# Group-norm head statistics moved from PE matmuls and PSUM to DVE 32x32 transposes and bn_stats, with the semaphores, waits and mask table reworked to match

A Trainium2 kernel in raw Bass, reviewed for correctness before it was run.

## The reference

~~~python
import numpy as np
import jax
import jax.numpy as jnp
def _softmax(x, axis=-1):
    return jax.nn.softmax(x, axis=axis)
def _gelu(x):
    return jax.nn.gelu(x, approximate=True)
def _silu(x):
    return jax.nn.silu(x)
def _sigmoid(x):
    return jax.nn.sigmoid(x)
def _layernorm(x, axis=-1, eps=1e-05):
    m = jnp.mean(x, axis=axis, keepdims=True)
    v = jnp.var(x, axis=axis, keepdims=True)
    return (x - m) / jnp.sqrt(v + eps)
def _scatter_add(tgt, idx, src, axis=0):
    return tgt.at[idx].add(src)
def _segment_sum(src, seg, n):
    return jax.ops.segment_sum(src, seg, n)
kernel_name = 'mk_seq_preln_d1_jaxref_r4_61c83c'
def setup_inputs(seed: int=0):
    np.random.seed(seed)
    _w = jnp.asarray
    def _L0_attn_setup():
        import jax, jax.numpy as jnp
        import numpy as np
        D_MODEL = 256
        N_HEADS = 16
        D_HEAD = D_MODEL // N_HEADS
        B, T = (2, 512)
        EPS = 1e-05
        key = jax.random.key(seed)
        ks = jax.random.split(key, 5)
        s = 1.0 / np.sqrt(D_MODEL)
        return {'x': jax.random.normal(ks[0], (B, T, D_MODEL), dtype=jnp.float32), 'W_q': jax.random.normal(ks[1], (D_MODEL, D_MODEL), dtype=jnp.float32) * s, 'W_k': jax.random.normal(ks[2], (D_MODEL, D_MODEL), dtype=jnp.float32) * s, 'W_v': jax.random.normal(ks[3], (D_MODEL, D_MODEL), dtype=jnp.float32) * s, 'W_o': jax.random.normal(ks[4], (D_MODEL, D_MODEL), dtype=jnp.float32) * s, 'gn_weight': jnp.ones((D_MODEL,), dtype=jnp.float32), 'gn_bias': jnp.zeros((D_MODEL,), dtype=jnp.float32)}
    _L0_attn_in = _L0_attn_setup()
    def _L0_ffn_setup():
        import jax, jax.numpy as jnp
        import numpy as np
        E = 8
        TOPK = 2
        PRIME = 11
        HASH_OFF = 7919
        N_SHARED = 1
        key = jax.random.key(seed)
        ks = jax.random.split(key, 8)
        B, T, C, Hs, Hr = (4, 2048, 256, 512, 256)
        sc = lambda k, shape, fan: jax.random.normal(k, shape, jnp.float32) * fan ** (-0.5)
        return {'x': jax.random.normal(ks[0], (B, T, C), jnp.float32), 't_emb': jax.random.normal(ks[1], (B, C), jnp.float32), 'sw1': sc(ks[2], (C, Hs), C), 'sb1': jnp.zeros((Hs,), jnp.float32), 'sw3': sc(ks[3], (C, Hs), C), 'sb3': jnp.zeros((Hs,), jnp.float32), 'sw2': sc(ks[4], (Hs, C), Hs), 'sb2': jnp.zeros((C,), jnp.float32), 'w1': sc(ks[5], (E, C, Hr), C), 'b1': jnp.zeros((E, Hr), jnp.float32), 'w2': sc(ks[6], (E, Hr, C), Hr), 'b2': jnp.zeros((E, C), jnp.float32)}
    _L0_ffn_in = _L0_ffn_setup()
    _d = {'L0_attn_x': _L0_attn_in['x'], 'L0_attn_W_q': _L0_attn_in['W_q'], 'L0_attn_W_k': _L0_attn_in['W_k'], 'L0_attn_W_v': _L0_attn_in['W_v'], 'L0_attn_W_o': _L0_attn_in['W_o'], 'L0_attn_gn_weight': _L0_attn_in['gn_weight'], 'L0_attn_gn_bias': _L0_attn_in['gn_bias'], 'L0_ffn_t_emb': _L0_ffn_in['t_emb'], 'L0_ffn_sw1': _L0_ffn_in['sw1'], 'L0_ffn_sb1': _L0_ffn_in['sb1'], 'L0_ffn_sw3': _L0_ffn_in['sw3'], 'L0_ffn_sb3': _L0_ffn_in['sb3'], 'L0_ffn_sw2': _L0_ffn_in['sw2'], 'L0_ffn_sb2': _L0_ffn_in['sb2'], 'L0_ffn_w1': _L0_ffn_in['w1'], 'L0_ffn_b1': _L0_ffn_in['b1'], 'L0_ffn_w2': _L0_ffn_in['w2'], 'L0_ffn_b2': _L0_ffn_in['b2']}
    _x0 = _d['L0_attn_x']
    _d['L0_attn_x'] = jax.random.normal(jax.random.fold_in(jax.random.key(seed), 1), (4, 1024, 256), dtype=_x0.dtype)
    del _x0
    return _d
def reference(L0_attn_x, L0_attn_W_q, L0_attn_W_k, L0_attn_W_v, L0_attn_W_o, L0_attn_gn_weight, L0_attn_gn_bias, L0_ffn_t_emb, L0_ffn_sw1, L0_ffn_sb1, L0_ffn_sw3, L0_ffn_sb3, L0_ffn_sw2, L0_ffn_sb2, L0_ffn_w1, L0_ffn_b1, L0_ffn_w2, L0_ffn_b2):
    def _L0_attn_ref(x, W_q, W_k, W_v, W_o, gn_weight, gn_bias):
        import jax, jax.numpy as jnp
        import numpy as np
        D_MODEL = 256
        N_HEADS = 16
        D_HEAD = D_MODEL // N_HEADS
        B, T = (2, 512)
        EPS = 1e-05
        b, t, dm = x.shape
        h, dh = (N_HEADS, D_HEAD)
        gammas = 1.0 - 2.0 ** (-5.0 - jnp.arange(h, dtype=jnp.float32))
        q = (x @ W_q.T).reshape(b, t, h, dh)
        k = (x @ W_k.T).reshape(b, t, h, dh)
        v = (x @ W_v.T).reshape(b, t, h, dh)
        idx = jnp.arange(t)
        diff = idx[:, None] - idx[None, :]
        pow_ = jnp.maximum(diff, 0).astype(jnp.float32)
        decay = jnp.where(diff >= 0, gammas[:, None, None] ** pow_, 0.0)
        scale = jnp.sqrt(jnp.float32(dh))
        attn = jnp.einsum('bihd,bjhd->bhij', q, k) * decay[None] / scale
        y = jnp.einsum('bhij,bjhd->bihd', attn, v)
        mean = y.mean(axis=(1, 3), keepdims=True)
        var = y.var(axis=(1, 3), keepdims=True)
        yn = (y - mean) / jnp.sqrt(var + EPS)
        yn = yn.reshape(b, t, dm) * gn_weight + gn_bias
        return yn @ W_o.T
    def _L0_ffn_ref(x, t_emb, sw1, sb1, sw3, sb3, sw2, sb2, w1, b1, w2, b2):
        import jax, jax.numpy as jnp
        import numpy as np
        E = 8
        TOPK = 2
        PRIME = 11
        HASH_OFF = 7919
        N_SHARED = 1
        B, T, C = x.shape
        N = B * T
        xf = x.reshape(N, C)
        shared = jax.nn.silu(xf @ sw1 + sb1) * (xf @ sw3 + sb3) @ sw2 + sb2
        tok = jnp.arange(N)
        out = jnp.zeros((N, C), x.dtype)
        for k in range(TOPK):
            exp_ids = (tok * PRIME + k * HASH_OFF) % E
            sort_idx = jnp.argsort(exp_ids)
            xs = xf[sort_idx].reshape(E, N // E, C)
            h = jax.nn.gelu(jnp.einsum('enc,ech->enh', xs, w1) + b1[:, None, :], approximate=False)
            y = jnp.einsum('enh,ehc->enc', h, w2) + b2[:, None, :]
            out = out.at[sort_idx].add(y.reshape(N, C))
        out = out / TOPK
        return ((shared + out) / (N_SHARED + 1)).reshape(B, T, C)
    x = L0_attn_x
    x = x + _L0_attn_ref(_layernorm(x, axis=-1), L0_attn_W_q, L0_attn_W_k, L0_attn_W_v, L0_attn_W_o, L0_attn_gn_weight, L0_attn_gn_bias)
    x = x + _L0_ffn_ref(_layernorm(x, axis=-1), L0_ffn_t_emb, L0_ffn_sw1, L0_ffn_sb1, L0_ffn_sw3, L0_ffn_sb3, L0_ffn_sw2, L0_ffn_sb2, L0_ffn_w1, L0_ffn_b1, L0_ffn_w2, L0_ffn_b2)
    return x
_drawn_inputs = setup_inputs
def setup_inputs(seed=0):
    import zlib
    import numpy as np
    out = dict(_drawn_inputs(seed))
    spreads = {'L0_attn_gn_weight': (1.0, 0.2),
     'L0_attn_gn_bias': (0.0, 0.1),
     'L0_ffn_sb1': (0.0, 0.375),
     'L0_ffn_sb3': (0.0, 0.393),
     'L0_ffn_sb2': (0.0, 0.1),
     'L0_ffn_b1': (0.0, 0.503),
     'L0_ffn_b2': (0.0, 0.341)}
    factors = {}
    for name, (base, spread) in spreads.items():
        noise = np.random.default_rng([zlib.crc32(name.encode()), seed]).standard_normal(out[name].shape)
        drawn = base * np.exp(spread * noise) if base else spread * noise
        out[name] = jnp.asarray(drawn.astype(out[name].dtype))
    for name, factor in factors.items():
        out[name] = (out[name] * factor).astype(out[name].dtype)
    return out
~~~

## The kernel before

This version passed the check below.

Parts that the change does not touch are left out, as marked.

~~~python
import itertools
from contextlib import ExitStack
import concourse.bass as bass
from concourse import mybir
F32 = mybir.dt.float32
F32R = mybir.dt.float32r
ALU = mybir.AluOpType
ACT = mybir.ActivationFunctionType
P = 128
NBATCH, T, D = 4, 1024, 256
CB = D // P
NH, DH = 16, 16
EPS = 1e-5
SUPER = 256
NSUP = T // SUPER
PARTS = NBATCH * NSUP
TILES = SUPER // P
CH = 64
CPS = SUPER // CH
CPB = T // CH
GROUPS = NH * DH // P
PAIRS = 4
NE = 8
HS, HR = 512, 256
MS, MR = HS // P, HR // P
HALF = T // 2
WARM_UP = 4
TURNED = 3
ORDER = [NE - 1] + list(range(NE - 1))
HIGH_STEPS = (0, 1, 2, 3, 4, 6, 7, 8, 10, 11, 12)
LOAD_STEPS = (0, 1, 2, 3, 4, 5, 6, 7, 9)
LN2_GATES, BIAS_GATES = (1, 2, 3, 4), (5, 6)
LOW_STEPS = (2, 3, 4, 6, 7, 8, 10, 11, 12, 14, 15)
MASK_COLS = dict(ident=(0, P), blockmask=(P, 2 * P), headmean=(2 * P, 3 * P), causal=(3 * P, 3 * P + CH),
                  parity=(3 * P + CH, 3 * P + CH + 2), fade=(3 * P + CH + 2, 3 * P + CH + 4))
MASK_W = 3 * P + CH + 4
class SplitWeight:
    def __init__(self, nc, ctx, name, shape, lo_first=False):
        if not lo_first:
            self.hi = ctx.enter_context(nc.sbuf_tensor(name + "_hi", shape, F32R))
        with nc.sbuf_tensor(name + "_raw", shape, F32) as self.raw:
            pass
        self.lo = ctx.enter_context(nc.sbuf_tensor(name + "_lo", shape, F32R))
        if lo_first:
            self.hi = ctx.enter_context(nc.sbuf_tensor(name + "_hi", shape, F32R))
    def flat(self, part, first=0, end=None):
        a = part[:, first:end]
        return a.rearrange("p a b -> p (a b)") if len(a.shape) == 3 else a.rearrange("p a b c -> p (a b c)")
class JoinedWeight:
    def __init__(self, nc, ctx, name, shape):
        p, n, *rest = shape
        with ExitStack() as at:
            at.enter_context(nc.sbuf_tensor(name + "_before", shape, F32))
            self.raw = at.enter_context(nc.sbuf_tensor(name + "_raw", shape, F32))
        self.both = ctx.enter_context(nc.sbuf_tensor(name + "_both", [p, 2 * n, *rest], F32R))
        self.hi, self.lo = self.both[:, 0:n], self.both[:, n:2 * n]
def moe_retention(nc, xa, xt, xs, wattn, gnw, gnb, sw1, sw3, sw2, w1, w2, sb1, sb3, b1, sb2, b2, decay, masks, out):
    bias_dram = nc.dram_tensor("bias_scratch", [NE, D], F32).ap()
    rstd_dram = nc.dram_tensor("rstd_scratch", [PARTS, SUPER], F32).ap()
    x1_dram = nc.dram_tensor("x1_scratch", [NBATCH, P, NE * D], F32).ap()
    last = NBATCH - 1
    with ExitStack() as ctx:
        def sem(name):
            return ctx.enter_context(nc.semaphore(name))
        banks = [ctx.enter_context(nc.psum_tensor(f"bank{i}", [P, 512], F32)) for i in range(8)]
# ... lines 66 to 72 left out
        def sb(name, shape, dt=F32, stack=ctx):
            return stack.enter_context(nc.sbuf_tensor(name, shape, dt))
# ... lines 75 to 82 left out
        ln_mv = sb("ln_mv", [P, TILES, 2])
        ln_ve = sb("ln_ve", [P, TILES])
        ln_r = sb("ln_r", [P, 32])
        ln_turned = sb("ln_turned", [P, 32])
        ln2_st = sb("ln2_st", [P, 4, 6])
        ln2_mv = sb("ln2_mv", [P, 4, 2])
        ln2_ve = sb("ln2_ve", [P, 4])
        ln2_r = sb("ln2_r", [P, 4])
        y_st = sb("y_st", [P, GROUPS, NSUP, 6])
        y_mv = sb("y_mv", [P, GROUPS, 2])
        y_mh, y_d, y_dd, y_e, y_ve, y_r, y_a, y_ma, y_b = (
            sb(n, [P, GROUPS]) for n in ("y_mh", "y_d", "y_dd", "y_e", "y_ve", "y_r", "y_a", "y_ma", "y_b"))
        s1b = sb("s1b", [P, MS])
        s3b = sb("s3b", [P, MS])
        r1b = sb("r1b", [P, NE, MR])
        xres = sb("xres", [P, NE, D])
        hf = [xres[:, MR * i:MR * (i + 1), :] for i in range(2)]
        w1_split = SplitWeight(nc, ctx, "w1", [P, NE, CB, HR], lo_first=True)
        w2_split = JoinedWeight(nc, ctx, "w2", [P, NE, MR, D])
        with ExitStack() as phase1:
            def sb_1(name, shape, dt=F32):
# ... lines 104 to 120 left out
            for i in range(2):
                if i:
                    with nc.sbuf_tensor("wqkv_raw", [P, 3, CB, D], F32) as wqkv_raw, nc.sbuf_tensor("minus_mean", [P, P], F32R) as minus_mean:
                        pass
                yhi[i] = sb_1(f"yhi{i}", [P, GROUPS, NE, P], F32R)
                if i:
                    with nc.sbuf_tensor("slot_scratch", [P, 3, D], F32) as slot_scratch:
# ... lines 128 to 132 left out
            with nc.sbuf_tensor("w_lack", [P, 3, D], F32) as w_lack:
# ... lines 134 to 148 left out
        elo = [sb(f"elo{i}", [P, MR, 2 * P], F32R) for i in range(4)]
        x2t = sb("x2t", [P, CB, T])
        slot_bias = sb("slot_bias", [P, NE, D])
        def const(name):
            return msk[:, slice(*MASK_COLS[name])]
        def slots_of_y():
            return y_bank[:].rearrange("p (g n s) -> p g s n", g=GROUPS, s=NE)
        def expert_buffer(e):
            return 3 if e == NE - 1 else e % 3
        ident, headmean, causal, parity, fade = (const(n) for n in ("ident", "headmean", "causal", "parity", "fade"))
        x_landed = [sem(f"x_landed{i}") for i in range(NSUP)]
        w_landed = [sem(f"w{n}_landed") for n in "qkvo"]
        xt_landed = [sem(f"xt_landed{i}") for i in range(2)]
        rstd_turned, rstd_stored, rstd_landed, x_scaled = (sem(n) for n in ("rstd_turned", "rstd_stored", "rstd_landed", "x_scaled"))
        ln_cleared = sem("ln_cleared")
        mean_set, wmean_done, wmean_copied, w_centred, wchi_ready, wclo_ready = (
            sem(n) for n in ("mean_set", "wmean_done", "wmean_copied", "w_centred", "wchi_ready", "wclo_ready"))
        x0_landed, ident_landed = sem("x0_landed"), sem("ident_landed")
        deck_landed, decq_landed = sem("deck_landed"), sem("decq_landed")
# ... lines 168 to 172 left out
        dve_passed, pool_passed = sem("dve_passed"), sem("pool_passed")
        ln_stats, ln_aggr, ln_var, ln_rstd, xn_ready = (sem(n) for n in ("ln_stats", "ln_aggr", "ln_var", "ln_rstd", "xn_ready"))
        t_done, xhi_ready, xlo_ready = sem("t_done"), sem("xhi_ready"), sem("xlo_ready")
        q_done, k_done, v_done, kt_done = (sem(n) for n in ("q_done", "k_done", "v_done", "kt_done"))
        qT_ready, kT_ready, keo_ready, v_copied, kexp_copied = (
            sem(n) for n in ("qT_ready", "kT_ready", "keo_ready", "v_copied", "kexp_copied"))
        sc_done, pm_ready, y_done, yhi_ready, ylo_ready, y_stats = (
            sem(n) for n in ("sc_done", "pm_ready", "y_done", "yhi_ready", "ylo_ready", "y_stats"))
        s_done, s_first, s_ready, s_carried = (sem(n) for n in ("s_done", "s_first", "s_ready", "s_carried"))
        gn_aggr, gn_mean, gn_dev, gn_sq, gn_e, gn_var, gn_ve, gn_rstd, gn_a, gn_ma, gn_ready = (
            sem(n) for n in ("gn_aggr", "gn_mean", "gn_dev", "gn_sq", "gn_e", "gn_var", "gn_ve", "gn_rstd", "gn_a", "gn_ma", "gn_ready"))
        wohi_ready, wolo_ready, bb_ready, ob_done, ob_copied, xres_biased, o_done, x1_ready = (
            sem(n) for n in ("wohi_ready", "wolo_ready", "bb_ready", "ob_done", "ob_copied", "xres_biased", "o_done", "x1_ready"))
        ffn_landed = [sem(f"ffn{i}_landed") for i in range(11)]
        ffn_scaled, ffn_hi, ffn_lo = sem("ffn_scaled"), sem("ffn_hi"), sem("ffn_lo")
        c2_landed, bias_landed, xr_landed, stored = (sem(n) for n in ("c2_landed", "bias_landed", "xr_landed", "stored"))
        xl_landed = [sem(f"xl{i}_landed") for i in range(2)]
        bias_part, bias_stored, slots_landed = sem("bias_part"), sem("bias_stored"), sem("slots_landed")
        ln2_stats, ln2_aggr, ln2_var, ln2_rstd, xn2_ready = (
            sem(n) for n in ("ln2_stats", "ln2_aggr", "ln2_var", "ln2_rstd", "xn2_ready"))
# ... lines 193 to 208 left out
        def _(sp):
# ... lines 210 to 254 left out
            sp.dma_start(xin[0][:, 0, :], xa[0, :, 0, :]).then_inc(x_landed[0], 16)
            sp.dma_start(ident, masks[:, slice(*MASK_COLS["ident"])]).then_inc(ident_landed, 16)
            sp.dma_start(wqkv_raw[:, 0], wattn[:, 0]).then_inc(w_landed[0], 16)
            load_x(1)
# ... lines 259 to 358 left out
        def _(pe):
            def split_product(o, w, x, first=True, last=True):
                n = len(w)
                for c in range(n):
# ... lines 363 to 387 left out
            def project_v(h):
# ... lines 389 to 397 left out
                mm.then_inc(v_done, 1)
            def project_channels(bank, i, done):
                x = [(xhi[:, c, :], xlo[:, c, :]) for c in range(CB)]
                for g in range(GROUPS):
# ... lines 402 to 421 left out
                for t in range(TILES):
                    for g in range(GROUPS):
                        o = (t * GROUPS + g) * P
                        mm = nc.tensor.transpose(c_bank[:, o:o + P], kT[:, g, t * P:(t + 1) * P], ident)
                mm.then_inc(kt_done, 1)
            def scores(h):
                pe.wait_ge(keo_ready, h + 1)
                pe.wait_ge(qT_ready, h + 1)
                b, s = h // NSUP, h % NSUP
                if b and s == 1:
                    pe.wait_ge(gn_ve, b)
                elif b and s == 2:
                    pe.wait_ge(ob_copied, b)
                elif b and s == 3:
                    pe.wait_ge(x1_ready, (b - 1) * 4 + 2)
                elif b > 1:
                    pe.wait_ge(x1_ready, (b - 1) * 4)
                for c in range(CPS):
                    for g in range(GROUPS):
                        o = (c * GROUPS + g) * CH
                        for p in range(PAIRS):
                            at = slice(32 * p, 32 * p + 32)
                            mm = nc.tensor.matmul(p_bank[p][:, o:o + CH], keo[at, c, g, :, :],
                                                  qT[h % 2][at, g, c * CH:(c + 1) * CH], start=True, stop=True)
                mm.then_inc(sc_done, 1)
# ... lines 447 to 473 left out
            def from_scores(h, opens):
                pe.wait_ge(pm_ready, (h + 1) * PAIRS)
                if h == 0:
                    pe.wait_ge(wmean_copied, 2)
                if h and opens:
                    pe.wait_ge(y_stats, h)
                for c in range(CPS):
                    for g in range(GROUPS):
                        o = g * SUPER + c * CH
                        for p in range(PAIRS):
                            mm = nc.tensor.matmul(y_bank[32 * p:32 * p + 32, o:o + CH], vexp[h % 2][:, c, g * PAIRS + p, :],
                                                  pm[p][:, c * GROUPS + g, :], start=(opens and c == 0 and g == 0), stop=not opens,
                                                  skip_group_check=True)
                if not opens:
                    mm.then_inc(y_done, 1)
            def head_means(b, bank):
                pe.wait_ge(gn_aggr, b + 1)
                nc.tensor.matmul(bank[:, 0:GROUPS], headmean, y_mv[:, :, 0], start=True, stop=True).then_inc(gn_mean, 1)
            def head_vars(b, bank):
                pe.wait_ge(gn_e, b + 1)
                nc.tensor.matmul(bank[:, 8:8 + GROUPS], headmean, y_e[:], start=True, stop=True).then_inc(gn_var, 1)
            def output_bias(b, bank):
                pe.wait_ge(bb_ready, b + 1)
                for c in range(CB):
                    mm = nc.tensor.matmul(bank[:, 0:D], y_bb[:, c, :], wo_raw[:, c, :], start=(c == 0), stop=(c == CB - 1))
                mm.then_inc(ob_done, 1)
            def output(b, j, bank):
                if j == 0:
                    pe.wait_ge(ylo_ready, (b + 1) * NSUP)
                    pe.wait_ge(wolo_ready, b + 1)
# ... lines 504 to 507 left out
            def step(h):
                b, s = h // NSUP, h % NSUP
                if h + 1 == PARTS:
                    state_sums(h)
                    transpose_x2(0)
                    pe.wait_ge(pm_ready, h * PAIRS + 1)
                    output(b - 1, 2, p_bank[2])
                    from_state(h, True)
                    transpose_x2(1)
                    pe.wait_ge(pm_ready, h * PAIRS + 2)
                    output(b - 1, 3, p_bank[3])
                    for j in (2, 3):
                        pe.wait_ge(pm_ready, h * PAIRS + (j + 1))
                        transpose_x2(j)
                    from_scores(h, False)
                    return
                project_k(h + 1)
                if b and s == 0:
                    pe.wait_ge(pm_ready, h * PAIRS + 1)
                    head_means(b - 1, p_bank[0])
                project_q(h + 1)
                state_sums(h)
                from_scores(h, True)
                if b and s == 1:
                    output_bias(b - 1, p_bank[1])
                if b and s >= 2:
                    for j in range(2 * (s - 2), 2 * (s - 2) + 2):
                        output(b - 1, j, p_bank[j])
                k_by_tokens(h + 1)
                if h + 2 < TURNED:
                    transpose_x(h + 2)
                if b and s == 0:
                    head_vars(b - 1, p_bank[0])
                project_v(h + 1)
                from_state(h, False)
                scores(h + 1)
            def transpose_x2(j):
                half, c = j // CB, j % CB
                if c == 0:
                    pe.wait_ge(xn2_ready, half + 1)
                for t in range(4):
                    mm = nc.tensor.transpose(t2_bank[j][:, t * P:(t + 1) * P],
                                             xl[:, 4 * half + t, c * P:(c + 1) * P], ident)
                mm.then_inc(t2_done, 1)
            def shared(b, i):
# ... lines 553 to 558 left out
                for w13, bank, done, read in ((sw1_split, h1_bank, h1_done, sil_ready), (sw3_split, h3_bank, h3_done, gf_ready)):
                    if i >= 2:
                        pe.wait_ge(read, b * 8 + (i - 1))
                    w = [(w13.hi[:, c, m * P:(m + 1) * P], w13.lo[:, c, m * P:(m + 1) * P]) for c in range(CB)]
                    split_product(bank[m % 2][:], w, x).then_inc(done, 1)
            def expert(b, q):
                e = ORDER[q]
# ... lines 566 to 628 left out
            pe.wait_ge(wmean_copied, 1)
            scores(0)
            weight_means(0, y_bank[:, 0:D])
            weight_means(2, y_bank[:, D:2 * D])
            for h in range(PARTS):
                step(h)
            pe.wait_ge(c2_landed, 48)
            pe.wait_ge(ffn_lo, 2)
            shared(0, 0)
            head_means(last, c_bank)
            shared(0, 1)
            head_vars(last, c_bank)
            shared(0, 2)
            shared(0, 3)
            pe.wait_ge(x1_ready, last * 4)
            output_bias(last, p_bank[3])
            for j in range(4):
                if j == 3:
                    pe.wait_ge(ob_copied, NBATCH)
                output(last, j, last_out_bank[j])
            for i in range(MS, 2 * MS):
# ... lines 650 to 658 left out
        def _(act):
            def by_heads(dst, bank):
                src = bank[:].rearrange("p (t r h e) -> p t r h e", t=TILES, h=2, e=DH)
                dst = dst[:].rearrange("p (t f) r (h e) -> p t f r h e", f=2, h=2)
# ... lines 663 to 670 left out
            def copy_k(h):
                act.wait_ge(kt_done, h + 1)
                by_heads(kexp, c_bank).then_inc(kexp_copied, 1)
            def spread_k(h):
                act.wait_ge(kT_ready, h + 1)
# ... lines 676 to 679 left out
            def copy_mean_k():
                act.wait_ge(wmean_done, 1)
                nc.scalar.activation(w_lack[:, 0, :], p_bank[0][:, 0:D], ACT.Copy).then_inc(wmean_copied, 1)
            def copy_means_qv():
                act.wait_ge(wmean_done, 3)
# ... lines 685 to 703 left out
            def high_wo(b):
                act.wait_ge(gn_a, b + 1)
                if b == 0:
                    act.wait_ge(w_landed[3], 16)
# ... lines 708 to 711 left out
                hi.then_inc(wohi_ready, 1)
            def copy_bias(b, bank):
                act.wait_ge(ob_done, b + 1)
                nc.scalar.activation(o_bias[:], bank[:, 0:D], ACT.Copy).then_inc(ob_copied, 1)
# ... lines 716 to 832 left out
        def _(dve):
# ... lines 834 to 862 left out
            def scale_x(h):
                x = xin_t[h % 2]
                dve.wait_ge(xt_landed[h % 2], (h - TURNED + 2) // 2 * 16)
                dve.wait_ge(rstd_landed, (h - TURNED + 1) * 16)
                nc.vector.tensor_tensor(x[:], x[:], rstd_row[h % 2][:].unsqueeze(1).broadcast_to([P, CB, SUPER]), ALU.mult).then_inc(x_scaled, 1)
            def low_split_x(h):
                dve.wait_ge(xhi_ready, h + 2)
                nc.vector.tensor_tensor(xlo[:], xin_t[h % 2][:], xhi[:].bitcast(F32), ALU.subtract).then_inc(xlo_ready, 1)
            def high_x(h):
                dve.wait_ge(t_done, h + 2)
                dve.wait_ge(v_done, h)
                nc.vector.tensor_copy(xhi[:].rearrange("p c t -> p (c t)"), b_bank[:]).then_inc(xhi_ready, 1)
            def low_x(h):
                dve.wait_ge(xhi_ready, h + 2)
                nc.vector.tensor_tensor(xlo[:].rearrange("p c t -> p (c t)"), b_bank[:],
                                        xhi[:].rearrange("p c t -> p (c t)").bitcast(F32), ALU.subtract).then_inc(xlo_ready, 1)
            def decay_k(h):
                dve.wait_ge(k_done, h + 1)
                nc.vector.tensor_tensor(kT[:], c_bank[:].rearrange("p (g t) -> p g t", g=GROUPS), dec[:, 1],
                                        ALU.mult).then_inc(kT_ready, 1)
            def decay_q(h):
                dve.wait_ge(q_done, h + 1)
                nc.vector.tensor_tensor(qT[h % 2][:], b_bank[:].rearrange("p (g t) -> p g t", g=GROUPS), dec[:, 0],
                                        ALU.mult).then_inc(qT_ready, 1)
            def mask_scores(h, pairs):
                dve.wait_ge(sc_done, h + 1)
                for p in pairs:
                    nc.vector.tensor_tensor(pm[p][:], p_bank[p][:].rearrange("p (a i) -> p a i", i=CH),
                                            causal.unsqueeze(1).broadcast_to([P, CPS * GROUPS, CH]), ALU.mult).then_inc(pm_ready, 1)
            def add_state(h):
                b, s = h // NSUP, h % NSUP
# ... lines 894 to 898 left out
                else:
                    dve.wait_ge(s_carried, b * (NSUP - 1) + s)
                    nc.vector.tensor_tensor(now[:, :, 1:3, :], sums[:, :, 0:2, :],
                                            now[:, :, 0, :].unsqueeze(2).broadcast_to([P, GROUPS, 2, 32]), ALU.add).then_inc(s_first, 1)
                dve.wait_ge(s_first, h + 1)
                nc.vector.tensor_tensor(now[:, :, 3:5, :], sums[:, :, 2:4, :],
                                        now[:, :, 2, :].unsqueeze(2).broadcast_to([P, GROUPS, 2, 32]), ALU.add).then_inc(s_ready, 1)
            def carry_state(h):
                if h % NSUP == NSUP - 1:
# ... lines 908 to 913 left out
            def low_y(h):
# ... lines 915 to 919 left out
                nc.vector.tensor_tensor(ylo[b % 2][:, :, :, at], slots_of_y(), yhi[b % 2][:, :, :, at].bitcast(F32),
                                        ALU.subtract).then_inc(ylo_ready, 1)
            def y_sums(h):
                dve.wait_ge(yhi_ready, h + 1)
                for g in range(GROUPS):
                    st = nc.vector.bn_stats(y_st[:, g, h % NSUP, :], y_bank[:, g * SUPER:(g + 1) * SUPER])
                st.then_inc(y_stats, 1)
            def gn_channels(b):
                passed(y_stats, (b + 1) * NSUP)
                for g in range(GROUPS):
                    ag = nc.vector.bn_aggr(y_mv[:, g, :], y_st[:, g, :, :].rearrange("p s k -> p (s k)"))
                ag.then_inc(gn_aggr, 1)
            def gn_spread(b, bank):
                dve.wait_ge(gn_mean, b + 1)
                nc.vector.tensor_copy(y_mh[:], bank[:, 0:GROUPS])
                nc.vector.tensor_tensor(y_d[:], bank[:, 0:GROUPS], y_mv[:, :, 0], ALU.subtract).then_inc(gn_dev, 1)
                dve.wait_ge(gn_dev, b + 1)
                nc.vector.tensor_tensor(y_dd[:], y_d[:], y_d[:], ALU.mult).then_inc(gn_sq, 1)
                dve.wait_ge(gn_sq, b + 1)
                nc.vector.tensor_tensor(y_e[:], y_dd[:], y_mv[:, :, 1], ALU.add).then_inc(gn_e, 1)
            def gn_eps(b, bank):
                dve.wait_ge(gn_var, b + 1)
                nc.vector.tensor_scalar(y_ve[:], bank[:, 8:8 + GROUPS], EPS, None, ALU.add).then_inc(gn_ve, 1)
            def gn_affine(b):
                dve.wait_ge(gn_rstd, b + 1)
                nc.vector.tensor_tensor(y_a[:], y_r[:], gn_w[:], ALU.mult).then_inc(gn_a, 1)
                dve.wait_ge(gn_a, b + 1)
                nc.vector.tensor_tensor(y_ma[:], y_mh[:], y_a[:], ALU.mult).then_inc(gn_ma, 1)
                dve.wait_ge(gn_ma, b + 1)
                nc.vector.tensor_tensor(y_b[:], gn_b[:], y_ma[:], ALU.subtract).then_inc(gn_ready, 1)
            def low_wo(b):
                dve.wait_ge(wohi_ready, b + 1)
                if b:
                    dve.wait_ge(o_done, b * 4)
                for c in range(CB):
                    lo = nc.vector.scalar_tensor_tensor(wo_lo[:, c, :], wo_raw[:, c, :], y_a[:, c:c + 1], wo_hi[:, c, :].bitcast(F32),
                                                        ALU.mult, ALU.subtract)
                lo.then_inc(wolo_ready, 1)
            def residual(b, j, bank):
                dve.wait_ge(xres_biased, b * 4 + (j + 1))
                dve.wait_ge(o_done, b * 4 + (j + 1))
                part = xres[:, 2 * j:2 * j + 2, :].rearrange("p s d -> p (s d)")
                nc.vector.tensor_tensor(part, bank[:], part, ALU.add).then_inc(x1_ready, 1)
            def step(h):
                b, s = h // NSUP, h % NSUP
                if h + 1 < PARTS:
                    mask_scores(h, range(PAIRS))
                    decay_k(h + 1)
                    decay_q(h + 1)
                    add_state(h)
                    if b and s == 0:
                        gn_spread(b - 1, p_bank[0])
                    carry_state(h)
                else:
                    mask_scores(h, (2,))
                    add_state(h)
                    mask_scores(h, (3, 0, 1))
                    low_x2(0, 0)
                    low_x2(0, 1)
                    low_x2(0, 2)
                    low_x2(0, 3)
# ... lines 981 to 987 left out
                    ln2_apply(0, 0)
                    ln2_sums(0, 1)
                if h + 1 == PARTS:
                    y_sums(h)
                    gn_channels(b)
                    for j in (2, 3):
                        residual(b - 1, j, p_bank[j])
                    low_y(h)
                    return
                if b and s == 0:
                    gn_eps(b - 1, p_bank[0])
                if TURNED <= h + 2 < PARTS:
                    scale_x(h + 2)
                if b and s >= 2:
                    for j in range(2 * (s - 2), 2 * (s - 2) + 2):
                        residual(b - 1, j, p_bank[j])
                if h + 2 == PARTS:
                    ln2_apply(0, 1)
                if h + 2 < TURNED:
                    high_x(h + 2)
# ... lines 1008 to 1018 left out
            def ln2_sums(b, half):
# ... lines 1020 to 1024 left out
                for t in range(4):
                    ag = nc.vector.bn_aggr(ln2_mv[:, t, :], ln2_st[:, t, :])
                ag.then_inc(ln2_aggr, 1)
                dve.wait_ge(ln2_aggr, b * 2 + (half + 1))
                nc.vector.tensor_scalar(ln2_ve[:], ln2_mv[:, :, 1], EPS, None, ALU.add).then_inc(ln2_var, 1)
            def ln2_apply(b, half):
                dve.wait_ge(ln2_rstd, b * 2 + (half + 1))
# ... lines 1032 to 1035 left out
            def turn_x2(b, first, end):
                for n in range(first, end):
# ... lines 1038 to 1043 left out
                    if n % 16 == 15:
                        tr.then_inc(x2t_ready, 1)
            def low_x2(b, j):
                half, c = j // CB, j % CB
# ... lines 1048 to 1054 left out
            def gate(b, i):
# ... lines 1056 to 1060 left out
                nc.vector.scalar_tensor_tensor(gf[i % 3][:], h3_bank[i % 2][:], s3b[:, m:m + 1], sil[i % 2][:],
                                               ALU.add, ALU.mult).then_inc(gf_ready, 1)
            def low_gate(b, i):
                half, m = i // MS, i % MS
                dve.wait_ge(ghi_ready, b * 8 + (i + 1))
                nc.vector.tensor_tensor(glo[half][:, m, :], gf[i % 3][:], ghi[half][:, m, :].bitcast(F32),
                                        ALU.subtract).then_inc(glo_ready, 1)
            def low_expert(b, q):
                k = expert_buffer(ORDER[q])
                dve.wait_ge(ehi_ready, b * NE + (q + 1))
                nc.vector.tensor_tensor(elo[k][:], hf[q % 2][:], ehi[k][:].bitcast(F32), ALU.subtract).then_inc(elo_ready, 1)
            def add_slot(b, s):
                if s == 0:
# ... lines 1074 to 1113 left out
            def beside_gates(b, i):
# ... lines 1115 to 1117 left out
                if i - (b == 0) in BIAS_GATES:
# ... lines 1119 to 1122 left out
                    at = slice(4 * n, 4 * n + 4)
                    nc.vector.tensor_tensor(xr[:, at, :], xr[:, at, :], slot_bias[:, at, :], ALU.add).then_inc(biased, 1)
            for i in range(2):
                nc.vector.memset(vexp[i][:], 0.0).then_inc(v_cleared, 1)
# ... lines 1127 to 1131 left out
            def low_w(i):
                lo, raw, hi = (w[:, (1, 0, 2)[i]] for w in (wqkv_lo, wqkv_raw, wqkv_hi))
                dve.wait_ge(whi_ready, i + 1)
                nc.vector.tensor_tensor(lo, raw, hi.bitcast(F32), ALU.subtract).then_inc(wlo_ready, 1)
            low_w(0)
            for t in range(TILES):
                dve.wait_ge(xhi_ready, t + 1)
                at = slice(t * P, (t + 1) * P)
                nc.vector.tensor_tensor(xlo[:, :, at], x0_bank[t][:, 0:CB * P].rearrange("p (c t) -> p c t", c=CB),
                                        xhi[:, :, at].bitcast(F32), ALU.subtract).then_inc(xlo_ready, 1)
            low_w(1)
            ln_sums(1)
# ... lines 1144 to 1146 left out
            ln_apply(1)
            dve.wait_ge(decq_landed, 16)
            decay_q(0)
            dve.wait_ge(msk_landed, 16)
            ln_sums(2)
            high_x(1)
            low_x(1)
            ln_apply(2)
            dve.wait_ge(gn_landed, 32)
            for h in range(PARTS):
                step(h)
            gate(0, 0)
            gn_spread(last, c_bank)
            low_gate(0, 0)
            gate(0, 1)
            gn_eps(last, c_bank)
            low_gate(0, 1)
            gn_affine(last)
            low_wo(last)
            gate(0, 2)
            gate(0, 3)
            low_gate(0, 2)
            ln2_sums(1, 0)
            for j in range(4):
                residual(last, j, last_out_bank[j])
# ... lines 1172 to 1189 left out
        def _(pool):
# ... lines 1191 to 1193 left out
            def ln_power(h):
                pool.wait_ge(ln_var, h + 1)
                if h > TURNED:
                    pool.wait_ge(rstd_turned, h - TURNED)
                nc.gpsimd.tensor_tensor(ln_r[:, 0:TILES], ln_ve[:], minus_half[:, 0:TILES], ALU.pow).then_inc(ln_rstd, 1)
            def gn_power(b):
                pool.wait_ge(gn_ve, b + 1)
                nc.gpsimd.tensor_tensor(y_r[:], y_ve[:], minus_half[:, 0:GROUPS], ALU.pow).then_inc(gn_rstd, 1)
            def spread_bias(b):
                pool.wait_ge(gn_ready, b + 1)
                if b:
                    pool.wait_ge(ob_done, b)
                nc.gpsimd.tensor_copy(y_bb[:], y_b[:].unsqueeze(2).broadcast_to([P, GROUPS, P])).then_inc(bb_ready, 1)
            def bias_xres(b):
                pool.wait_ge(ob_copied, b + 1)
                for j in range(4):
                    pool.wait_ge(xres_landed[j], (b + 1) * 16)
                    part = xres[:, 2 * j:2 * j + 2, :]
                    nc.gpsimd.tensor_tensor(part, part, o_bias[:].unsqueeze(1).broadcast_to([P, 2, D]), ALU.add).then_inc(xres_biased, 1)
            def low_ffn(i):
                w, at = ffn_piece(i)
                passed(ffn_hi, i + 1)
                nc.gpsimd.tensor_tensor(w.lo[:, at], w.raw[:, at], w.hi[:, at].bitcast(F32), ALU.subtract).then_inc(ffn_lo, 1)
            def centre_w(i):
                pool.wait_ge(wmean_copied, 1 + (i > 0))
                at = wqkv_raw[:, (1, 0, 2)[i]]
                nc.gpsimd.tensor_tensor(at, at, w_lack[:, i, :].unsqueeze(1).broadcast_to([P, CB, D]), ALU.add).then_inc(w_centred, 1)
            def low_centred(i):
                lo, raw, hi = (w[:, (1, 0, 2)[i]] for w in (wqkv_lo, wqkv_raw, wqkv_hi))
                passed(wchi_ready, i + 1)
                nc.gpsimd.tensor_tensor(lo, raw, hi.bitcast(F32), ALU.subtract).then_inc(wclo_ready, 1)
            def step(h):
                b, s = h // NSUP, h % NSUP
# ... lines 1227 to 1237 left out
                if b and s == 0:
                    pool.wait_ge(gn_ready, b)
                elif h + 2 < PARTS:
                    pool.wait_ge(xlo_ready, h + 4)
# ... lines 1242 to 1254 left out
            def ln2_power(b, half):
                pool.wait_ge(ln2_var, b * 2 + (half + 1))
                nc.gpsimd.tensor_tensor(ln2_r[:], ln2_ve[:], minus_half[:], ALU.pow).then_inc(ln2_rstd, 1)
            def slot_biases():
                pool.wait_ge(bias_landed, 64)
                at = bias_in[:, 0, :]
                nc.gpsimd.tensor_tensor(at, at, bias_in[:, 1, :], ALU.add).then_inc(bias_part, 1)
                pool.wait_ge(bias_part, 1)
                nc.gpsimd.tensor_scalar(at, at, 0.5, None, ALU.mult).then_inc(bias_part, 1)
                pool.wait_ge(bias_part, 2)
                nc.gpsimd.tensor_tensor(at, at, bias_in[:, 2, :], ALU.add).then_inc(bias_part, 1)
                pool.wait_ge(bias_part, 3)
                nc.gpsimd.tensor_scalar(at, at, 0.5, None, ALU.mult).then_inc(bias_part, 1)
            nc.gpsimd.memset(ln_r[:], 0.0).then_inc(ln_cleared, 1)
            pool.wait_ge(ln_cleared, 1)
            nc.gpsimd.memset(minus_half[:], -0.5).then_inc(half_set, 1)
            pool.wait_ge(half_set, 1)
            nc.gpsimd.memset(kexp[:], 0.0).then_inc(kexp_cleared, 1)
            nc.gpsimd.memset(y_bb[:, 0, :], -1.0 / D).then_inc(mean_set, 1)
            pool.wait_ge(mean_set, 1)
            nc.gpsimd.tensor_copy(minus_mean[:], y_bb[:, 0, :]).then_inc(mean_set, 1)
            for h in range(3):
                ln_power(h)
            for h in range(PARTS):
                step(h)
            gn_power(last)
            spread_bias(last)
            bias_xres(last)
            with pool.Fori(0, last) as b:
                ln2_power(b + 1, 0)
                ln2_power(b + 1, 1)
def constants():
    import numpy as np
    residue = np.array([3 * s % NE for s in range(NE)])
    time = (np.arange(CH // NE)[:, None] * NE + residue[None, :]).reshape(-1)
    t = (np.arange(CPS)[:, None] * CH + time[None, :]).reshape(-1).astype(np.float64)
    gamma = 1.0 - 2.0 ** (-5.0 - np.arange(NH, dtype=np.float64))
    head = (np.arange(GROUPS)[None, :] * P + np.arange(P)[:, None]) // DH
    decay = np.stack([gamma[head][:, :, None] ** t * DH ** -0.5, gamma[head][:, :, None] ** -t], 1).astype(np.float32)
    masks = np.zeros((P, MASK_W), np.float32)
    own = (np.arange(P)[:, None] // DH == np.arange(P)[None, :] // DH).astype(np.float32)
    masks[:, slice(*MASK_COLS["ident"])] = np.eye(P)
    masks[:, slice(*MASK_COLS["blockmask"])] = own
    masks[:, slice(*MASK_COLS["headmean"])] = own / DH
    masks[:, slice(*MASK_COLS["causal"])] = np.tile(time[None, :] >= time[:, None], (2, 1))
    masks[:, slice(*MASK_COLS["fade"])] = gamma[head] ** SUPER
    masks[:, slice(*MASK_COLS["parity"])] = (np.arange(P)[:, None] // DH % 2) == np.arange(2)[None, :]
    return decay, masks, residue
def kernel(**inputs):
    import numpy as np
    import concourse.bacc as bacc
    from concourse.bass_utils import run_bass_kernel_spmd
    f = {k: np.asarray(v) for k, v in inputs.items()}
# ... lines 1308 to 1335 left out
    args = {k: nc.dram_tensor(k, v.shape, mybir.dt.from_np(v.dtype), kind="ExternalInput").ap() for k, v in arrays.items()}
    out = nc.dram_tensor("out", [NBATCH, P, NE * D], F32, kind="ExternalOutput").ap()
# ... lines 1338 to 1342 left out
~~~

## The change

The retention group norm needs each head's mean and variance over 16 channels that sit on separate partitions. The old code averaged them with two small matmuls against `headmean`, through a PSUM bank. The new code turns the per-channel means and variances with 32x32 DVE transposes, so that a head's channels lie along the free dimension. It combines them with `bn_stats`/`bn_aggr`, then spreads mean and rstd back to the channels with a second pair of transposes. This takes the tensor engine and its bank waits out of the chain and shortens the mask constants.

~~~diff
--- before.py
+++ after.py
@@ -30,11 +30,10 @@
 HIGH_STEPS = (0, 1, 2, 3, 4, 6, 7, 8, 10, 11, 12)
 LOAD_STEPS = (0, 1, 2, 3, 4, 5, 6, 7, 9)
 LN2_GATES, BIAS_GATES = (1, 2, 3, 4), (5, 6)
 LOW_STEPS = (2, 3, 4, 6, 7, 8, 10, 11, 12, 14, 15)
-MASK_COLS = dict(ident=(0, P), blockmask=(P, 2 * P), headmean=(2 * P, 3 * P), causal=(3 * P, 3 * P + CH),
-                  parity=(3 * P + CH, 3 * P + CH + 2), fade=(3 * P + CH + 2, 3 * P + CH + 4))
-MASK_W = 3 * P + CH + 4
+MASK_COLS = dict(ident=(0, P), causal=(P, P + CH), parity=(P + CH, P + CH + 2), fade=(P + CH + 2, P + CH + 4))
+MASK_W = P + CH + 4
 class SplitWeight:
     def __init__(self, nc, ctx, name, shape, lo_first=False):
         if not lo_first:
             self.hi = ctx.enter_context(nc.sbuf_tensor(name + "_hi", shape, F32R))
@@ -88,11 +87,13 @@
         ln2_mv = sb("ln2_mv", [P, 4, 2])
         ln2_ve = sb("ln2_ve", [P, 4])
         ln2_r = sb("ln2_r", [P, 4])
         y_st = sb("y_st", [P, GROUPS, NSUP, 6])
-        y_mv = sb("y_mv", [P, GROUPS, 2])
-        y_mh, y_d, y_dd, y_e, y_ve, y_r, y_a, y_ma, y_b = (
-            sb(n, [P, GROUPS]) for n in ("y_mh", "y_d", "y_dd", "y_e", "y_ve", "y_r", "y_a", "y_ma", "y_b"))
+        y_mv, y_turned, y_back = (sb(n, [P, 2, 32]) for n in ("y_mv", "y_turned", "y_back"))
+        y_hst = sb("y_hst", [P, 4, 6])
+        y_hmv = sb("y_hmv", [P, 4, 2])
+        y_hb = sb("y_hb", [P, 2, 2, DH])
+        y_ve, y_r, y_a, y_ma, y_b = (sb(n, [P, GROUPS]) for n in ("y_ve", "y_r", "y_a", "y_ma", "y_b"))
         s1b = sb("s1b", [P, MS])
         s3b = sb("s3b", [P, MS])
         r1b = sb("r1b", [P, NE, MR])
         xres = sb("xres", [P, NE, D])
@@ -154,9 +155,9 @@
         def slots_of_y():
             return y_bank[:].rearrange("p (g n s) -> p g s n", g=GROUPS, s=NE)
         def expert_buffer(e):
             return 3 if e == NE - 1 else e % 3
-        ident, headmean, causal, parity, fade = (const(n) for n in ("ident", "headmean", "causal", "parity", "fade"))
+        ident, causal, parity, fade = (const(n) for n in ("ident", "causal", "parity", "fade"))
         x_landed = [sem(f"x_landed{i}") for i in range(NSUP)]
         w_landed = [sem(f"w{n}_landed") for n in "qkvo"]
         xt_landed = [sem(f"xt_landed{i}") for i in range(2)]
         rstd_turned, rstd_stored, rstd_landed, x_scaled = (sem(n) for n in ("rstd_turned", "rstd_stored", "rstd_landed", "x_scaled"))
@@ -178,10 +179,11 @@
             sem(n) for n in ("qT_ready", "kT_ready", "keo_ready", "v_copied", "kexp_copied"))
         sc_done, pm_ready, y_done, yhi_ready, ylo_ready, y_stats = (
             sem(n) for n in ("sc_done", "pm_ready", "y_done", "yhi_ready", "ylo_ready", "y_stats"))
         s_done, s_first, s_ready, s_carried = (sem(n) for n in ("s_done", "s_first", "s_ready", "s_carried"))
-        gn_aggr, gn_mean, gn_dev, gn_sq, gn_e, gn_var, gn_ve, gn_rstd, gn_a, gn_ma, gn_ready = (
-            sem(n) for n in ("gn_aggr", "gn_mean", "gn_dev", "gn_sq", "gn_e", "gn_var", "gn_ve", "gn_rstd", "gn_a", "gn_ma", "gn_ready"))
+        gn_cleared, gn_aggr, gn_turned, gn_hst, gn_hmv, gn_ve, gn_rstd, gn_spread, gn_back, gn_a, gn_ma, gn_ready = (
+            sem(n) for n in ("gn_cleared", "gn_aggr", "gn_turned", "gn_hst", "gn_hmv", "gn_ve", "gn_rstd", "gn_spread", "gn_back",
+                             "gn_a", "gn_ma", "gn_ready"))
         wohi_ready, wolo_ready, bb_ready, ob_done, ob_copied, xres_biased, o_done, x1_ready = (
             sem(n) for n in ("wohi_ready", "wolo_ready", "bb_ready", "ob_done", "ob_copied", "xres_biased", "o_done", "x1_ready"))
         ffn_landed = [sem(f"ffn{i}_landed") for i in range(11)]
         ffn_scaled, ffn_hi, ffn_lo = sem("ffn_scaled"), sem("ffn_hi"), sem("ffn_lo")
@@ -427,15 +429,13 @@
             def scores(h):
                 pe.wait_ge(keo_ready, h + 1)
                 pe.wait_ge(qT_ready, h + 1)
                 b, s = h // NSUP, h % NSUP
-                if b and s == 1:
-                    pe.wait_ge(gn_ve, b)
-                elif b and s == 2:
+                if b and s == 2:
                     pe.wait_ge(ob_copied, b)
                 elif b and s == 3:
                     pe.wait_ge(x1_ready, (b - 1) * 4 + 2)
-                elif b > 1:
+                elif b > 1 and s == 0:
                     pe.wait_ge(x1_ready, (b - 1) * 4)
                 for c in range(CPS):
                     for g in range(GROUPS):
                         o = (c * GROUPS + g) * CH
@@ -485,14 +485,8 @@
                                                   pm[p][:, c * GROUPS + g, :], start=(opens and c == 0 and g == 0), stop=not opens,
                                                   skip_group_check=True)
                 if not opens:
                     mm.then_inc(y_done, 1)
-            def head_means(b, bank):
-                pe.wait_ge(gn_aggr, b + 1)
-                nc.tensor.matmul(bank[:, 0:GROUPS], headmean, y_mv[:, :, 0], start=True, stop=True).then_inc(gn_mean, 1)
-            def head_vars(b, bank):
-                pe.wait_ge(gn_e, b + 1)
-                nc.tensor.matmul(bank[:, 8:8 + GROUPS], headmean, y_e[:], start=True, stop=True).then_inc(gn_var, 1)
             def output_bias(b, bank):
                 pe.wait_ge(bb_ready, b + 1)
                 for c in range(CB):
                     mm = nc.tensor.matmul(bank[:, 0:D], y_bb[:, c, :], wo_raw[:, c, :], start=(c == 0), stop=(c == CB - 1))
@@ -521,11 +515,8 @@
                         transpose_x2(j)
                     from_scores(h, False)
                     return
                 project_k(h + 1)
-                if b and s == 0:
-                    pe.wait_ge(pm_ready, h * PAIRS + 1)
-                    head_means(b - 1, p_bank[0])
                 project_q(h + 1)
                 state_sums(h)
                 from_scores(h, True)
                 if b and s == 1:
@@ -535,10 +526,8 @@
                         output(b - 1, j, p_bank[j])
                 k_by_tokens(h + 1)
                 if h + 2 < TURNED:
                     transpose_x(h + 2)
-                if b and s == 0:
-                    head_vars(b - 1, p_bank[0])
                 project_v(h + 1)
                 from_state(h, False)
                 scores(h + 1)
             def transpose_x2(j):
@@ -634,11 +623,9 @@
                 step(h)
             pe.wait_ge(c2_landed, 48)
             pe.wait_ge(ffn_lo, 2)
             shared(0, 0)
-            head_means(last, c_bank)
             shared(0, 1)
-            head_vars(last, c_bank)
             shared(0, 2)
             shared(0, 3)
             pe.wait_ge(x1_ready, last * 4)
             output_bias(last, p_bank[3])
@@ -926,26 +913,38 @@
                 st.then_inc(y_stats, 1)
             def gn_channels(b):
                 passed(y_stats, (b + 1) * NSUP)
                 for g in range(GROUPS):
-                    ag = nc.vector.bn_aggr(y_mv[:, g, :], y_st[:, g, :, :].rearrange("p s k -> p (s k)"))
+                    ag = nc.vector.bn_aggr(y_mv[:, :, g], y_st[:, g, :, :].rearrange("p s k -> p (s k)"))
                 ag.then_inc(gn_aggr, 1)
-            def gn_spread(b, bank):
-                dve.wait_ge(gn_mean, b + 1)
-                nc.vector.tensor_copy(y_mh[:], bank[:, 0:GROUPS])
-                nc.vector.tensor_tensor(y_d[:], bank[:, 0:GROUPS], y_mv[:, :, 0], ALU.subtract).then_inc(gn_dev, 1)
-                dve.wait_ge(gn_dev, b + 1)
-                nc.vector.tensor_tensor(y_dd[:], y_d[:], y_d[:], ALU.mult).then_inc(gn_sq, 1)
-                dve.wait_ge(gn_sq, b + 1)
-                nc.vector.tensor_tensor(y_e[:], y_dd[:], y_mv[:, :, 1], ALU.add).then_inc(gn_e, 1)
-            def gn_eps(b, bank):
-                dve.wait_ge(gn_var, b + 1)
-                nc.vector.tensor_scalar(y_ve[:], bank[:, 8:8 + GROUPS], EPS, None, ALU.add).then_inc(gn_ve, 1)
+                dve.wait_ge(gn_aggr, b + 1)
+                for k in range(2):
+                    tr = nc.vector.transpose(y_turned[:, k, :], y_mv[:, k, :])
+                tr.then_inc(gn_turned, 1)
+            def gn_heads(b):
+                dve.wait_ge(gn_turned, b + 1)
+                for k in range(2):
+                    for n in range(2):
+                        st = nc.vector.bn_stats(y_hst[:, 2 * k + n, :], y_turned[:, k, n * DH:(n + 1) * DH])
+                st.then_inc(gn_hst, 1)
+                dve.wait_ge(gn_hst, b + 1)
+                for n in range(4):
+                    ag = nc.vector.bn_aggr(y_hmv[:, n, :], y_hst[:, n, :])
+                ag.then_inc(gn_hmv, 1)
+                dve.wait_ge(gn_hmv, b + 1)
+                nc.vector.scalar_tensor_tensor(y_ve[:], y_hmv[:, 0:2, 1], EPS, y_hmv[:, 2:4, 0], ALU.add, ALU.add).then_inc(gn_ve, 1)
+                nc.vector.tensor_copy(y_hb[:, 0], y_hmv[:, 0:2, 0].unsqueeze(2).broadcast_to([P, 2, DH]))
             def gn_affine(b):
                 dve.wait_ge(gn_rstd, b + 1)
-                nc.vector.tensor_tensor(y_a[:], y_r[:], gn_w[:], ALU.mult).then_inc(gn_a, 1)
+                nc.vector.tensor_copy(y_hb[:, 1], y_r[:].unsqueeze(2).broadcast_to([P, 2, DH])).then_inc(gn_spread, 1)
+                dve.wait_ge(gn_spread, b + 1)
+                for k in range(2):
+                    tr = nc.vector.transpose(y_back[:, k, :], y_hb[:, k].rearrange("p n c -> p (n c)"))
+                tr.then_inc(gn_back, 1)
+                dve.wait_ge(gn_back, b + 1)
+                nc.vector.tensor_tensor(y_a[:], y_back[:, 1, 0:GROUPS], gn_w[:], ALU.mult).then_inc(gn_a, 1)
                 dve.wait_ge(gn_a, b + 1)
-                nc.vector.tensor_tensor(y_ma[:], y_mh[:], y_a[:], ALU.mult).then_inc(gn_ma, 1)
+                nc.vector.tensor_tensor(y_ma[:], y_back[:, 0, 0:GROUPS], y_a[:], ALU.mult).then_inc(gn_ma, 1)
                 dve.wait_ge(gn_ma, b + 1)
                 nc.vector.tensor_tensor(y_b[:], gn_b[:], y_ma[:], ALU.subtract).then_inc(gn_ready, 1)
             def low_wo(b):
                 dve.wait_ge(wohi_ready, b + 1)
@@ -967,9 +966,9 @@
                     decay_k(h + 1)
                     decay_q(h + 1)
                     add_state(h)
                     if b and s == 0:
-                        gn_spread(b - 1, p_bank[0])
+                        gn_heads(b - 1)
                     carry_state(h)
                 else:
                     mask_scores(h, (2,))
                     add_state(h)
@@ -993,10 +992,8 @@
                     for j in (2, 3):
                         residual(b - 1, j, p_bank[j])
                     low_y(h)
                     return
-                if b and s == 0:
-                    gn_eps(b - 1, p_bank[0])
                 if TURNED <= h + 2 < PARTS:
                     scale_x(h + 2)
                 if b and s >= 2:
                     for j in range(2 * (s - 2), 2 * (s - 2) + 2):
@@ -1152,15 +1149,15 @@
             high_x(1)
             low_x(1)
             ln_apply(2)
             dve.wait_ge(gn_landed, 32)
+            dve.wait_ge(gn_cleared, 1)
             for h in range(PARTS):
                 step(h)
             gate(0, 0)
-            gn_spread(last, c_bank)
+            gn_heads(last)
             low_gate(0, 0)
             gate(0, 1)
-            gn_eps(last, c_bank)
             low_gate(0, 1)
             gn_affine(last)
             low_wo(last)
             gate(0, 2)
@@ -1272,8 +1269,9 @@
             nc.gpsimd.memset(kexp[:], 0.0).then_inc(kexp_cleared, 1)
             nc.gpsimd.memset(y_bb[:, 0, :], -1.0 / D).then_inc(mean_set, 1)
             pool.wait_ge(mean_set, 1)
             nc.gpsimd.tensor_copy(minus_mean[:], y_bb[:, 0, :]).then_inc(mean_set, 1)
+            nc.gpsimd.memset(y_mv[:], 0.0).then_inc(gn_cleared, 1)
             for h in range(3):
                 ln_power(h)
             for h in range(PARTS):
                 step(h)
@@ -1291,12 +1289,9 @@
     gamma = 1.0 - 2.0 ** (-5.0 - np.arange(NH, dtype=np.float64))
     head = (np.arange(GROUPS)[None, :] * P + np.arange(P)[:, None]) // DH
     decay = np.stack([gamma[head][:, :, None] ** t * DH ** -0.5, gamma[head][:, :, None] ** -t], 1).astype(np.float32)
     masks = np.zeros((P, MASK_W), np.float32)
-    own = (np.arange(P)[:, None] // DH == np.arange(P)[None, :] // DH).astype(np.float32)
     masks[:, slice(*MASK_COLS["ident"])] = np.eye(P)
-    masks[:, slice(*MASK_COLS["blockmask"])] = own
-    masks[:, slice(*MASK_COLS["headmean"])] = own / DH
     masks[:, slice(*MASK_COLS["causal"])] = np.tile(time[None, :] >= time[:, None], (2, 1))
     masks[:, slice(*MASK_COLS["fade"])] = gamma[head] ** SUPER
     masks[:, slice(*MASK_COLS["parity"])] = (np.arange(P)[:, None] // DH % 2) == np.arange(2)[None, :]
     return decay, masks, residue
~~~

## The check

The check is the build for the chip, then a run in the instruction-level simulator with its race detector on. The run must end, and the outputs must be finite and agree with the reference within bounds. The ways it can end:

A. it passes
B. a data race: two accesses to the same memory (SBUF, PSUM or DRAM) that nothing orders, a PSUM bank conflict among them
C. a semaphore race: a wait that different increments can meet, or an increment or clear that is not ordered with a wait and can change what the wait sees
D. deadlock or hang: instructions wait on each other for ever, whether the build finds the cycle, the simulator stops, or the run times out
E. NaN or inf turns up in an output or on the way
F. wrong values: finite, but they differ from the reference by more than the check allows
G. a read of memory that was never written or still holds another tile's data, or an access out of bounds
H. the build refuses the kernel: no space, an operand or instruction that the hardware rules do not allow, or a check of the builder such as low-precision accumulation
I. the chip stops the program with an error

## The review, before the run

**Layout and values.** `bn_aggr(y_mv[:, :, g], ...)` puts the mean in `y_mv[:, 0, g]` and the variance in `y_mv[:, 1, g]`.
- After the transpose, partition 32q+g holds the 32 channels of quadrant q in group g, which are two heads of 16.
- `y_hst` index `2 * k + n` makes `y_hmv[:, 0:2, 1]` the variance of means and `y_hmv[:, 2:4, 0]` the mean of variances. Their sum is the population variance of the head.
- The return trip gives `y_back[32q+16n+c, k, g]`, which is head (128g+32q+16n)/16. That matches the old `own` matrix and the `[P, GROUPS]` layout of `gn_w`.

**Unwritten data.** The transposes read all 32 columns, but `bn_aggr` fills two. `memset(y_mv[:], 0.0).then_inc(gn_cleared, 1)` covers the rest, and DVE waits for it before the first `step`. Unused partitions give variance 0, so `y_ve` is 1e-5 and the pow is about 316, which is finite.

**Same-engine ordering.** The Trainium skill's page "VectorE: DVE Perf Modes" says that the DRAIN does not make a read-after-write safe.
- Each stage therefore has its own wait: `gn_aggr`, `gn_turned`, `gn_hst`, `gn_hmv`, `gn_spread`, `gn_back`, `gn_a`, `gn_ma`.
- The copy into `y_hb[:, 0]` has no increment, but the later `y_hb[:, 1]` copy raises `gn_spread` before the transposes read either.
- Reuse in the next batch is covered by those same waits.

**DVE and Pool.** `y_ve` is rewritten only after `gn_affine` has waited for `gn_rstd`. Pool rewrites `y_r` only after the next `gn_ve`, which DVE raises after reading the old value.

**Counts.** `gn_channels` runs for batches 0 to 3. `gn_heads` runs for 0 to 2 at s == 0 and for `last` in the tail. Every `b + 1` target is met once. The change removes PE waits and adds DVE waits only on DVE, on Pool's early memset and on the existing `gn_rstd`, so no new cycle appears.

**Score banks.** With no statistics in `p_bank[0]`, scores at s == 1 need only the previous mask reads, covered by `pm_ready, (h + 1) * PAIRS`. The new `b > 1 and s == 0` keeps `x1_ready` where it was. For b = 2 it asks for 4, the four residuals of batch 0. The s == 2 and s == 3 waits are unchanged.

**Order once carried by PE.** `gn_a` no longer descends from the `head_means` and `head_vars` matmuls. For batches 0 to 2 DVE has still waited for `sc_done` of scores issued after the earlier outputs, for the last batch `residual` has waited for `o_done`, and `low_wo` keeps `o_done`. Rewriting the output weights stays ordered.

**Legality and space.** Fp32 DVE transposes and `[P, 6]` aggregation follow forms already in the kernel. The strided two-element `bn_aggr` output and the immediate in `scalar_tensor_tensor` look ordinary. New tiles cost 1152 bytes per partition; the mask table gives back 1024 and the removed small tiles 48. The net is about +80 bytes unpadded, or slightly negative with 32-byte padding. One semaphore is added.

**Least trusted place.** In the tail, `shared(0, 1)` used to follow `head_means(last, c_bank)`, whose `gn_aggr` wait put PE behind `low_x2(0, 2)` and `low_x2(0, 3)`.
- The `pm_ready` order suggests that `t2_bank[2]` and `t2_bank[3]` are `p_bank[0]` and `p_bank[1]`.
- If `h1_bank[1]` or `h3_bank[1]` is one of these, and the omitted start of `shared` waits only for half 0, PE could overwrite a bank still being read.
- The bank map and those waits are not shown. Later reuse is guarded by `sil_ready` and `gf_ready`, and the outputs wait for `wolo_ready`.
- This is the one suspicion that the visible lines do not close. A leftover use of a removed name in the omitted lines is a smaller one.

Chances: A 0.73, B 0.14, C 0.01, D 0.02, E 0.01, F 0.03, G 0.02, H 0.04, I 0.00.

Forecast: A

## The result

The version failed with a data race.

~~~text
PsumBankConflict: PSUM bank conflict (core 0): PE WRITE(bank0) and the earlier Activation READ(bank0) both use PSUM bank 0, partitions 0-31, and nothing orders them: the earlier instruction is Activation instruction #231 and engine PE is only synchronized with Activation instructions through #230. Two engines may not access one 2048-byte PSUM bank within the same 32-partition quadrant at the same time, reads included and whether or not their bytes overlap (here partitions 0-127 on Activation and 0-127 on PE): the bank is one single-ported RAM per partition and the hardware does not arbitrate. On trn2 the NEFF runs to completion and NRT reports TRAINIUM_NC_ERROR_TYPE_PSUM_COLLISION (NRT_EXEC_COMPLETED_WITH_ERR, code 1004), a colliding read can return corrupted data and a colliding Activation or DVE write is mostly dropped; measured for every pairing of a PE write, an Activation read or write and a DVE read or write in one block, clean across quadrants and across banks. Order the two with a semaphore wait, or put them on different banks. (neuron-cc's scheduler fences such pairs, in a pass concourse does not run; Tile serializes the accesses to each PSUM bank.)
Prior Instruction I-4718 : ACT Activation wait:S[t2_done]>=3 out=[dt.float32r@x2hi_set+512:[[2304, 128], [1, 512]]] in=[dt.float32@bank0_set:[[512, 128], [1, 512]], 0, 1, 0] func=ActivationFunctionType.Copy  update:S[x2hi_ready]++1
Current Instruction I-3536 :  PE Matmult out=[dt.float32@bank0_set:[[512, 128], [1, 512]]] in=[dt.float32r@x2hi_set:[[2304, 128], [1, 512]], dt.float32r@sw1_hi_set+128:[[1024, 128], [1, 128]]] start_tensor_calc=True stop_tensor_calc=False tile_size=(128, 128) tile_position=(0, 0) 
~~~

## The repair

A later version passed the same check. Against the failing version:

~~~diff
--- before.py
+++ after.py
@@ -618,18 +618,19 @@
             pe.wait_ge(wmean_copied, 1)
             scores(0)
             weight_means(0, y_bank[:, 0:D])
             weight_means(2, y_bank[:, D:2 * D])
             for h in range(PARTS):
                 step(h)
             pe.wait_ge(c2_landed, 48)
             pe.wait_ge(ffn_lo, 2)
             shared(0, 0)
+            pe.wait_ge(x2lo_ready, 4)
             shared(0, 1)
             shared(0, 2)
             shared(0, 3)
             pe.wait_ge(x1_ready, last * 4)
             output_bias(last, p_bank[3])
             for j in range(4):
                 if j == 3:
                     pe.wait_ge(ob_copied, NBATCH)
                 output(last, j, last_out_bank[j])
~~~

## Why

**The two instructions.** The earlier one is an Activation copy with `wait:S[t2_done]>=3` that reads `bank0_set` and raises `x2hi_ready`. `transpose_x2(j)` raises `t2_done` once per call. In the last `step` PE calls it for j = 0, 1, 2, 3, so the third increment is j = 2. Bank 0 is therefore `t2_bank[2]`, the first half-1 transpose of batch 0.

The later one is a PE matmul into the same bank. Its stationary operand is `sw1_hi_set+128`, which is c = 0, m = 1 in `w13.hi[:, c, m * P:(m + 1) * P]`. The moving operand starts at offset 0 of `x2hi_set`. With `split_product(bank[m % 2][:], w, x)` this is the opening matmul of `shared(0, 1)` into `h1_bank[1]`. So `h1_bank[1]` and `t2_bank[2]` are one bank.

**What ordered them before.** The old PE tail ran `shared(0, 0)`, then `head_means(last, c_bank)`, then `shared(0, 1)`. `head_means` began with `pe.wait_ge(gn_aggr, b + 1)`, which is 4 for the last batch. On DVE, the last `step` calls `low_x2(0, 0)` to `low_x2(0, 3)` before `y_sums(h)` and `gn_channels(b)`, and `gn_channels` raises `gn_aggr`. Reaching 4 thus put PE behind `low_x2(0, 2)`, the step that follows the Activation copy of the same bank. A statistics wait was also protecting a bank that has nothing to do with the statistics.

**What the change removed.** It deleted `head_means` and `head_vars`, their waits included. `shared(0, 1)` now follows `shared(0, 0)` directly. The visible bank guard in `shared`, `pe.wait_ge(read, b * 8 + (i - 1))`, applies only `if i >= 2`, so i = 1 has none. The tool reports the gap: PE is synchronized "only" through Activation instruction #230, and the copy is #231. This fits a wait in `shared` that covers half 0 alone.

**The repair.** The one added line is `pe.wait_ge(x2lo_ready, 4)` between `shared(0, 0)` and `shared(0, 1)`, where the lost wait stood. Four matches the four `low_x2` calls of batch 0. It makes PE wait until the split of all four transposed blocks is done, so it covers `t2_bank[3]` and DVE's own reads of these banks as well as the reported Activation read. It is a real order and not a mask, and the version with it passed with the race detector on. It also names the true dependency, so the order no longer depends on the group norm. No other line differs.

The new statistics chain (transposes, `bn_stats`, `y_hb`, `gn_cleared`) and the shorter mask table are not part of the fault; the repair leaves them as they were.

**Not settled.** The message shows one pair. Whether DVE's read of bank 0, or a read of `t2_bank[3]`, was also exposed was not reported. The exact waits in `shared` and `low_x2` are inferred from the message and from the repair.

## On a chip

Yes, it can do harm: the tool message, and the Trainium skill's page "PSUM — Partial Sum Buffer", say that a PE write and an Activation read on one bank and quadrant at the same time end the run with status 1004 and can corrupt the read. Even without a same-cycle collision, nothing in the code stops the `shared(0, 1)` matmul from overwriting transposed activations before they are copied to `x2hi`. Whether the two overlap on a given chip run depends on timing, which no run above shows.

## The review in hindsight

The review named the cause and then forecast A, with B at 0.14. Its "Least trusted place" says that the `gn_aggr` wait "put PE behind `low_x2(0, 2)` and `low_x2(0, 3)`" and that "PE could overwrite a bank still being read". It called this "the one suspicion that the visible lines do not close". The bank map and the opening waits of `shared` are left out of the listing, so certainty was not available.

The sentence "Later reuse is guarded by `sil_ready` and `gf_ready`" is right, but it does not lessen the suspicion. That guard is under `if i >= 2`, and the endangered call is i = 1.

Bank counting on visible lines would also have raised the odds. By the visible waits, at `shared(0, 1)` `y_bank` could still be due to be read by `low_y`, `c_bank` was carrying the old statistics, and `p_bank[2]` and `p_bank[3]` could still be waiting for `residual`. If all are distinct, only four of the eight banks are left for the two `h1_bank` and two `h3_bank` buffers. `p_bank[0]` and `p_bank[1]` must then be among them. The review had already tied those two to `t2_bank[2]` and `t2_bank[3]`. Since the old `shared(0, 0)` ran safely before the `gn_aggr` wait, the shared pair pointed at index 1.

The paragraph "Order once carried by PE" checked `gn_a` and the rewriting of the output weights, and the count paragraph checked that the targets are met and that no cycle appears; neither listed the bank reads that the deleted wait had ordered.

## What to carry to other kernels

When a change deletes an instruction together with its wait, list everything that the wait ordered by program order on the signalling engine, beyond the data it was named for. Then check the instructions that follow on the waiting engine for banks they share with those earlier readers. Guards of the form `if i >= 2` protect later uses of a rotating bank pair, so the first use of each bank needs its own order against the previous tenant. Wait on the semaphore that names the true dependency, as the repair does with `x2lo_ready`.
